# A change to a kernel

A Trainium2 kernel in raw Bass. Each change is traced through the code before it is run; then its result is given, and at the end why.

## The inputs

From the reference program:

~~~python
kernel_name = 'mk_seq_preln_d2_jaxref_r8_10c911'
~~~

The reference program's inputs, by name, type and shape:

~~~text
L0_attn_x: float32 [16, 512, 128]
L0_attn_Wq: float32 [128, 128]
L0_attn_Wk: float32 [128, 128]
L0_attn_Wv: float32 [128, 128]
L0_ffn_w_gate: int32 [384, 128]
L0_ffn_w_up: int32 [384, 128]
L0_ffn_w_down: int32 [128, 384]
L1_attn_mask: int32 [2, 256]
L1_attn_Wq: float32 [128, 128]
L1_attn_Wk: float32 [128, 128]
L1_attn_Wv: float32 [128, 128]
L1_attn_gq: float32 [8]
L1_attn_bq: float32 [8]
L1_attn_gk: float32 [8]
L1_attn_bk: float32 [8]
L1_attn_Wo: float32 [128, 128]
L1_attn_bo: float32 [128]
L1_ffn_norm_w: float32 [128]
L1_ffn_router_w: float32 [128, 8]
L1_ffn_w1: float32 [8, 128, 256]
L1_ffn_w3: float32 [8, 128, 256]
L1_ffn_w2: float32 [8, 256, 128]
~~~

## The kernel

This version passes the check below. Parts that the changes do not touch are left out, as marked.

~~~python
from contextlib import ExitStack
import concourse.bass as bass
from concourse import mybir
F32 = mybir.dt.float32
BF16 = mybir.dt.bfloat16
I32 = mybir.dt.int32
U32 = mybir.dt.uint32
ALU = mybir.AluOpType
ACT = mybir.ActivationFunctionType
X_AXIS = mybir.AxisListType.X
P = 128
BATCHES, SEQ, DIM = 16, 512, 128
TILES = SEQ // P
HEADS, HD = 16, 8
# ... lines 15 to 17 left out
EXPERTS, FF, LOOPS = 8, 256, 2
# ... lines 19 to 21 left out
def due(count):
    return not isinstance(count, int) or count > 0
def at_most(count, total):
    return min(count, total) if isinstance(count, int) else count
# ... lines 26 to 29 left out
        self.eng, self.sem, self.start, self.n = eng, sem, start, 0
    def link(self, ins):
        self.n += 1
        ins.then_inc(self.sem, 1)
        self.eng.wait_ge(self.sem, self.start + self.n)
# ... lines 35 to 57 left out
class Norm:
# ... lines 59 to 66 left out
    def part(self, e, g, s):
# ... lines 68 to 71 left out
        if s < self.GROUP:
            b = self.GROUP * g + s
            e.wait_ge(self.l0_added, 2 * (b + 1))
            for t in range(TILES):
                last = e.bn_stats(stats[:, TILES * s + t, :], tile_of(self.x, TILES * b + t))
            if s == self.GROUP - 1:
                last.then_inc(self.chain, 1)
# ... lines 79 to 106 left out
    def apply(self, e, dst, b):
        g, at = b // self.GROUP, TILES * (b % self.GROUP)
        for i in range(TILES):
            last = e.tensor_scalar(dst[:, i, :], tile_of(self.x, TILES * b + i), self.mean[:, g % 2, at + i:at + i + 1],
                                   self.rstd[:, g % 2, at + i:at + i + 1], ALU.subtract, ALU.mult)
        return last
# ... lines 113 to 129 left out
def load_chunk(sp, x, x_dram, x_in, k):
    own = slice(CHUNK * k, CHUNK * k + CHUNK)
    sp.dma_start(x[:, own, :], x_dram[:, own, :]).then_inc(x_in[k], 16)
def setup(nc, x, w, sides, ints, tri, kept, center, packed, heads, x_in, x_dram):
    L0 = 3
    n_mats = len(sides)
    with ExitStack() as ctx:
        raw = ctx.enter_context(nc.sbuf_tensor("raw", [P, n_mats, P], F32))
        rawi = ctx.enter_context(nc.sbuf_tensor("rawi", [P, 3 * len(ints), P], I32))
        rawf = ctx.enter_context(nc.sbuf_tensor("rawf", [P, 3 * len(ints), P], F32))
        ps = ctx.enter_context(nc.psum_tensor("ps_setup", [P, 2 + len(ints), 512], F32))
        def sem(name):
            return ctx.enter_context(nc.semaphore(name))
# ... lines 143 to 145 left out
        block = ctx.enter_context(nc.Block())
        @block.sync
        def _(sp):
            load_chunk(sp, x, x_dram, x_in, 0)
            for k, (_, src) in enumerate(sides):
                sp.dma_start(raw[:, k, :], src).then_inc(first_in if k < L0 else second_in, 16)
            for k in range(1, EARLY_CHUNKS):
                load_chunk(sp, x, x_dram, x_in, k)
        @block.gpsimd
        def _(pool):
            for m in (w["ident"], w["identb"]):
                last = pool.memset(m[:, :], 0.0)
            last.then_inc(const, 1)
            pool.wait_ge(const, 1)
            for m in (w["ident"], w["identb"]):
                last = pool.affine_select(out=m[:, :], in_=m[:, :], compare_op=ALU.not_equal, fill=1.0, base=0,
                                          pattern=[[-1, P]], channel_multiplier=1)
            last.then_inc(const, 1)
# ... lines 164 to 167 left out
            for m in (w["mask"], w["identx"], w["corner"], w["cornerx"]):
                last = pool.memset(m[:, :], 0.0)
# ... lines 170 to 185 left out
        @block.tensor
# ... lines 187 to 201 left out
        def placed(copy, k):
# ... lines 203 to 210 left out
            elif k in heads:
# ... lines 212 to 217 left out
        @block.scalar
# ... lines 219 to 228 left out
        @block.vector
        def _(dve):
# ... lines 231 to 237 left out
            for t in range(CHUNK):
                last = dve.bn_stats(center["stats"][:, t, :], x[:, t, :])
            last.then_inc(stats_made, 1)
# ... lines 241 to 247 left out
class Opening:
# ... lines 249 to 255 left out
    def loads(self, sp):
        for k in range(EARLY_CHUNKS, CHUNKS):
            load_chunk(sp, self.x, self.x_dram, self.x_in, k)
        for dst, src in self.small:
            sp.dma_start(dst, src).then_inc(self.small_in, 16)
    def fills(self, dve):
        for k in (32, 96):
            last = dve.memset(self.kept["QT"][k:k + 32, :, :, :].rearrange("p a q t -> p (a q t)"), 0.0)
        last.then_inc(self.rows_set, 1)
        for t in range(CHUNK, BATCHES * TILES):
            if t % CHUNK == 0:
                dve.wait_ge(self.x_in[t // CHUNK], 16)
            last = dve.bn_stats(self.center["stats"][:, t, :], self.x[:, t, :])
        last.then_inc(self.stats_made, 1)
# ... lines 270 to 272 left out
        for k, m in enumerate(self.deep):
            last = dve.tensor_reduce(self.wsum[:, k, :, :], m.rearrange("p (g e c) -> p g c e", e=HD, c=8), X_AXIS, ALU.add)
            if k == 0:
                last.then_inc(self.centered, 1)
        c.link(last)
# ... lines 278 to 281 left out
IT = 8
GROUPS = BATCHES * TILES // IT
# ... lines 284 to 289 left out
    c.link(dve.tensor_tensor(dst, key, best.unsqueeze(2).to_broadcast([P, IT, EXPERTS]), ALU.is_equal))
class Lead:
    ZT, SCRATCH, SENT = 14464, 15488, 3
    def __init__(self, sb, sem, x, w, rows_in):
        self.x, self.w, self.rows_in = x, w, rows_in
        self.xn, self.z = sb("xn", [P, IT, DIM], F32), sb("z", [P, IT, DIM], F32)
        self.sel = sb("sel", [P, 2, IT, EXPERTS], F32)
        self.at, self.weight, self.scat = sb("at", [P, 2, IT], F32), sb("weight", [P, 2, IT], F32), sb("scat", [P, 2, IT], I32)
        self.run_sum, self.region, self.falling = (sb(k, [P, EXPERTS], F32) for k in ("run_sum", "region", "falling"))
        self.upper, self.ones = sb("upper", [P, P], BF16), sb("ones", [P, P], BF16)
        self.const, self.chain = sem("const"), sem("chain")
        self.z_ready, self.xn_ready, self.scat_ready = sem("z_ready"), sem("xn_ready"), sem("scat_ready")
        self.t_made, self.t_used, self.r_made = sem("t_made"), sem("t_used"), sem("r_made")
# ... lines 303 to 309 stand in the diff
        self.psR = ps[:, 2, 0:IT * EXPERTS].rearrange("p (t e) -> p t e", e=EXPERTS)
        self.psK = ps[:, 2, IT * EXPERTS:(2 * IT + 1) * EXPERTS].rearrange("p (t e) -> p t e", e=EXPERTS)
        at, self.m = self.SCRATCH, {}
        for name in ("mean", "diff", "m2", "var", "rstd", "tmp", "mx", "tot", "both", "best", "second", "e2"):
            self.m[name] = big[:, at:at + IT]
            at += IT
        for name in ("lg", "sh", "sh2", "pr", "key", "slots"):
            self.m[name] = big[:, at:at + IT * EXPERTS].rearrange("p (t e) -> p t e", e=EXPERTS)
            at += IT * EXPERTS
        self.m["stats"] = big[:, at:at + 6 * IT].rearrange("p (t k) -> p t k", k=6)
        at += 6 * IT
        self.m["val"] = big[:, at:at + 2 * IT].rearrange("p (a t) -> p a t", a=2)
# ... lines 322 to 368 left out
    def vector(self, dve, off, u, x_added):
# ... lines 370 to 377 left out
        if (off, u) == (0, 0):
# ... lines 379 to 385 left out
            xs = self.x[:, 0:IT, :]
            for t in range(IT):
                last = dve.bn_stats(stats[:, t, :], xs[:, t, :])
            c.link(last)
# ... lines 390 to 399 left out
            c.link(dve.tensor_tensor(self.z[:, :, :], xs, each_row(mean), ALU.subtract))
# ... lines 401 to 405 left out
            dve.tensor_tensor(self.xn[:, :, :], self.z[:, :, :], each_row(rstd), ALU.mult).then_inc(self.xn_ready, 1)
# ... lines 407 to 432 left out
            dve.wait_ge(self.exp_ready, 1)
            c.link(dve.tensor_reduce(m["tot"], m["pr"], X_AXIS, ALU.add))
            c.link(dve.reciprocal(val[:, 0, :], m["tot"]))
            dve.wait_ge(self.e2_ready, 1)
            c.link(dve.tensor_tensor(val[:, 1, :], m["e2"], val[:, 0, :], ALU.mult))
            c.link(dve.scalar_tensor_tensor(m["both"], val[:, 0, :], 1e-9, val[:, 1, :], ALU.add, ALU.add))
            c.link(dve.reciprocal(m["both"], m["both"]))
            c.link(dve.tensor_tensor(self.weight[:, :, :], val, m["both"].unsqueeze(1).to_broadcast([P, 2, IT]), ALU.mult))
    def scatter(self, pool, i):
        if i == 0:
            pool.wait_ge(self.zeroed, 16 * STEPS)
            pool.wait_ge(self.xn_ready, 1)
# ... lines 445 to 451 stand in the diff
        self.signals = signals
def attention(nc, ctx, tag, ps, shared, x, w, kept, center, causal, after=None, opening=None, lead_pass=None):
    scale = 1.0 if causal else float(DIM) ** -0.5
    lead, split_lead = 2, 1 if causal else 2
    if True:
        def sb(name, shape, dt):
            return ctx.enter_context(nc.sbuf_tensor(tag + name, shape, dt))
        def sem(name):
            return ctx.enter_context(nc.semaphore(tag + name))
        S1, S2, O, M = (0, 1, 2), (3, 4, 5), 6, (7,)
        widths = [SEQ - P * i if causal else SEQ for i in range(TILES)]
        if causal:
# ... lines 464 to 473 left out
        xn, xnT, turnedT, rest, slots = (shared[k] for k in ("xn", "xnT", "turnedT", "rest", "slots"))
# ... lines 475 to 538 left out
        def read_before(g, r, use):
            for k in range(4 * r + use - len(M), 4 * r + use - 33, -len(M)):
                sem_, count, live = read_of(g, k // 4, k % 4)
                if live:
                    return sem_, count
            return None, 0
        def sync(sp, steps):
            def step(g, r):
                n, b, qd = 8 * g + r, 2 * g + r // 4, r % 4
                par = (r // 4) % 2
                if within(n - 1, STEPS):
                    own, q0 = ((r - 1) // 4) % 2, 2 * ((r - 1) % 4)
                    sp.wait_ge(mt_used, n)
                    for k in range(2):
                        sp.dma_start(QT[64 * k + 48:64 * k + 51, own, q0:q0 + 2, :], mrows[24 * k:24 * k + 24, (r - 1) % 2, :])\
                          .then_inc(m_placed, 16)
                if qd == 2 and within(b + 1, BATCHES):
                    for half in range(2):
                        for a, tile in ((0, QT), (1, KT)):
                            if half == 0:
                                if late and b == -1 and a == 0:
                                    sp.wait_ge(late.rows_set, 1)
                                sp.wait_ge(written[a], 32 * (b + 2))
                            pairs = slice(4 * half, 4 * half + 4)
                            for k in range(2):
                                sp.dma_start(tile[64 * k:64 * k + 48, 1 - par, pairs, :].rearrange("p q t -> p (q t)"),
                                             spread[1 - par, k, a].rearrange("s (e q) t -> (s e) q t", e=HD)[:, pairs, :]
                                             .rearrange("p q t -> p (q t)")).then_inc(filled[half], 16)
                if qd == (1 if causal else 3) and within(b + split_lead, BATCHES):
                    for a in range(2):
                        sp.wait_ge(parts_ready, 2 * (b + split_lead) + a + 1)
                        for k in range(2):
                            sp.dma_start(spread[(par + split_lead) % 2, k, a].rearrange("s p t -> p s t"),
# ... lines 572 to 574 left out
        def tensor(pe, steps, us=range(16)):
            def step(g, r):
                n, b, qd = 8 * g + r, 2 * g + r // 4, r % 4
                par = (r // 4) % 2
                def s1(k):
# ... lines 580 to 585 left out
                    elif after and k == 1:
# ... lines 587 to 630 left out
                def misc_free(use):
                    sem_, count = read_before(g, r, use)
                    if due(count):
                        pe.wait_ge(sem_, count)
                    elif after:
# ... lines 636 to 657 left out
                def passing(use):
# ... lines 659 to 663 left out
                    if qd == 0 and use == 3 and within(b + lead, BATCHES):
                        misc_free(use)
                        pe.wait_ge(xn_ready, b + lead + 1)
                        turned(use, lambda t: xn[:, t, :]).then_inc(xt_made, 1)
# ... lines 668 to 686 left out
                for u in us:
# ... lines 688 to 696 left out
                    elif u % 4 == 0:
# ... lines 698 to 702 left out
        def scalar(act, steps, us=range(16)):
            def step(g, r):
                n, b, qd = 8 * g + r, 2 * g + r // 4, r % 4
                par = (r // 4) % 2
                for u in us:
# ... lines 708 to 744 left out
                    if causal and qd == 0 and within(b + 1, BATCHES) and u in (2, 10):
# ... lines 746 to 749 left out
                        elif after:
# ... lines 751 to 767 left out
        def vector(dve, steps, us=range(16)):
            def step(g, r):
# ... lines 770 to 774 left out
                for u in us:
# ... lines 776 to 794 left out
                    if qd in (1, 3) and within(b - 1, BATCHES) and u == 14:
# ... lines 796 to 798 left out
                        sums = misc(r, 3).rearrange("p (m o c) -> p m o c", o=2, c=16)
                        c.link(dve.reciprocal(rec[:, :, :], sums[:, :, :, HD]))
# ... lines 801 to 803 left out
                        elif due(k - 3):
# ... lines 805 to 846 left out
        def gpsimd(pool, steps):
            def step(g, r):
# ... lines 849 to 863 left out
                if qd == 0 and within(b + lead, BATCHES):
                    if late and b + lead == CHUNK // TILES:
                        pool.wait_ge(late.centered, 1)
                    if after and b + lead in after.center_groups:
                        pool.wait_ge(after.centered, 1 + after.center_groups.index(b + lead))
# ... lines 869 to 875 left out
                    c.link(pool.tensor_tensor(xn[:, :, :], x[:, bass.ds(4 * (b + lead), TILES), :], mean, ALU.add))
                    pool.tensor_tensor(xn[:, :, :], xn[:, :, :], rstd, ALU.mult).then_inc(xn_ready, 1)
                def split(a):
# ... lines 879 to 882 left out
                    elif after:
# ... lines 884 to 895 left out
                if not causal and qd in (1, 3) and within(b - 1, BATCHES):
                    pool.wait_ge(fin_chain, 2 * (2 * (b - 1) + qd // 2 + 1))
                    cs = slice(64 * (qd // 2), 64 * (qd // 2) + 64)
                    xs = x[:, bass.ds(4 * (b - 1), TILES), cs]
                    pool.tensor_tensor(xs, xs, ao[:, 1 - par, :, cs], ALU.add).then_inc(x_added, 1)
                if causal and qd == 3 and within(b - 2, BATCHES):
                    pool.wait_ge(g_used, 2 * (b - 2) + 2)
                    xs = x[:, bass.ds(4 * (b - 2), TILES), :]
                    pool.tensor_tensor(xs, xs, proj[:, :, :], ALU.add).then_inc(x_added, 1)
# ... lines 905 to 911 left out
                if causal and within(n - 2, STEPS):
                    for i, last in ((0, 8), (1, 9), (2, 10), (3, 11)):
                        pool.wait_ge(exp_done, SLOTS * (n - 2) + last + 1)
# ... lines 915 to 930 left out
def swiglu_int(nc, ctx, ps, shared, x, w, center, before):
# ... lines 932 to 934 left out
    def sb(name, shape, dt):
        return ctx.enter_context(nc.sbuf_tensor("ffn_" + name, shape, dt))
    def sem(name):
        return ctx.enter_context(nc.semaphore("ffn_" + name))
    norm = Norm(sb, sem, x, before["x_added"])
    xn, xnT, sg = sb("xn", [P, TILES, DIM], F32), shared["ffn_xnT"], shared["ffn_sg"]
# ... lines 941 to 945 left out
    def tensor(pe, b, c):
# ... lines 947 to 969 left out
        if c == 1 and within(b + 1, BATCHES):
# ... lines 971 to 975 left out
            for t in range(TILES):
                mm = pe.transpose(ps[:, T, t * P:(t + 1) * P], xn[:, t, :], w["ident"][:, :])
# ... lines 978 to 991 left out
    def normed(dve, b):
        if due(b):
            dve.wait_ge(t_made, b)
        norm.apply(dve, xn, b).then_inc(xn_ready, 1)
    def vector(dve, b, c):
# ... lines 997 to 1006 left out
        if c == 1 and within(b - 1, BATCHES):
            dve.wait_ge(d_made, b)
            xs = x[:, bass.ds(4 * (b - 1), TILES), :]
            dve.tensor_tensor(xs, xs, ps[:, D[1 - r], :].rearrange("p (t d) -> p t d", d=DIM), ALU.add)\
               .then_inc(x_added, 1)
        if c == 2 and within(b - 1, BATCHES):
            dve.wait_ge(x_added, b)
            for t in range(TILES):
                k = TILES * (b - 1) + t
                last = dve.bn_stats(center["stats"][:, bass.ds(k, 1), :].rearrange("p a k -> p (a k)"), tile_of(x, k))
            last.then_inc(stats_made, 1)
            if b in CENTER_GROUPS[1:] + (BATCHES,):
                n = (CENTER_GROUPS[1:] + (BATCHES,)).index(b)
# ... lines 1020 to 1024 left out
def middle(nc, x, w, sides0, sides1, kept, center, rows_in, big, lead_pass, load_experts, opening):
    with ExitStack() as ctx:
        def sb(name, shape, dt):
            return ctx.enter_context(nc.sbuf_tensor("mid_" + name, shape, dt))
        def sem(name):
            return ctx.enter_context(nc.semaphore("mid_" + name))
        ps = ctx.enter_context(nc.psum_tensor("mid_ps", [P, 8, 512], F32))
        blank = sb("blank", [P, 512], F32)
        blanked, zeroed = sem("blanked"), sem("zeroed")
        shared = {k: sb(k, *v) for k, v in {
            "xn": ([P, TILES, DIM], F32), "xnT": ([P, 2, SEQ], F32), "turnedT": ([P, 2, SEQ], F32), "rest": ([P, 2, SEQ], F32),
# ... lines 1036 to 1039 left out
        for k, rows in (("ffn_xnT", lead_pass.xn), ("ffn_sg", lead_pass.z)):
            shared[k] = rows[:, :, :].rearrange("p (a t) d -> p a (t d)", a=2)
        lead_pass.place(big, ps, zeroed)
        spare, at = shared["PT"], 2 * 4 * P * TILES * (TILES + 1) // 2
        for k, n in (("qk", 2 * SEQ), ("squares", 2 * SEQ), ("gvar", P), ("grs", P), ("gtmp", P), ("aoT", SEQ), ("proj", SEQ),
                     ("thrown", 3 * SEQ // 2)):
            shared[k] = spare[:, at:at + n]
            at += n
        for k in ("qk", "squares"):
            shared[k] = shared[k].rearrange("p (a t) -> p a t", a=2)
        shared["proj"] = shared["proj"].rearrange("p (t d) -> p t d", d=DIM)
        shared["thrown"] = shared["thrown"].bitcast(BF16).rearrange("p (k t) -> p k t", k=3)
        first = attention(nc, ctx, "l0_", ps, shared, x, sides0, kept, center, causal=False, opening=opening)
        one = first.signals
        ffn = swiglu_int(nc, ctx, ps, shared, x, w, center, one)
        after = After(one, ffn.signals)
# ... lines 1056 to 1062 stand in the diff
                program(eng, (k // 4 - LEAD_IN,), range(4 * (k % 4), 4 * (k % 4) + 4))
        @block.sync
        def _(sp):
            late.loads(sp)
            first.sync(sp, range(-8, 0))
            sp.wait_ge(blanked, 1)
            for n in range(STEPS):
                first.sync(sp, (n,))
                own = slice(1024 * (n // 4), 1024 * (n // 4) + 1024)
                whole = rows_in[n % 4][own, :].rearrange("(p r) d -> p (r d)", p=P).rearrange("p (r n) -> p r n", n=512)
                sp.dma_start(whole, blank[:, :].unsqueeze(1).to_broadcast([P, 2, 512])).then_inc(zeroed, 16)
            first.sync(sp, range(STEPS, STEPS + 4))
            sp.wait_ge(late.small_in, 16 * len(w["small"]))
            second.sync(sp, range(-8, STEPS + 8))
            sp.wait_ge(zeroed, 16 * STEPS)
            sp.wait_ge(second.signals["av_done"], STEPS)
            load_experts(sp)
        @block.tensor
# ... lines 1081 to 1097 left out
        @block.scalar
# ... lines 1099 to 1111 left out
        @block.vector
# ... lines 1113 to 1138 left out
        @block.gpsimd
# ... lines 1140 to 1145 left out
def experts(nc, x, z, w13, w2, w_in, out_done, lead, w, tri, ins, out, rows_in):
    CHUNKS = 4
    SIDES = (LOOPS + 1) * GROUPS
    RING, HELD = 8, 8
    TURN, MULT, LAG = 6, 2, 8
    BANKS = 3
    STAGES, TABLES = 21, 8
    sizes = [1] + [2] * (GROUPS - 1) + [1]
    UNITS = len(sizes)
    first_of = [sum(sizes[:u]) for u in range(UNITS)]
    tiles_in = [2 * IT * n + EXPERTS - 1 for n in sizes]
    base_of = [sum(tiles_in[:u]) for u in range(UNITS + 1)]
    N = base_of[UNITS]
    PACK = 8
    words_in = [-(-n // PACK) for n in tiles_in]
# ... lines 1161 to 1167 stand in the diff
                 "g19 g20 g21 g22 g23").split()
    def length(k):
# ... lines 1170 to 1175 stand in the diff
        return k >= GROUPS
    def unit_at(n):
        return max(u for u in range(UNITS) if base_of[u] <= n)
    def stored_by(u, s):
        return 16 * sum(1 for n in range(base_of[u + 1]) if n % RING == s)
    with ExitStack() as ctx:
        def sb(name, shape, dt):
            return ctx.enter_context(nc.sbuf_tensor("moe_" + name, shape, dt))
        def sem(name):
            return ctx.enter_context(nc.semaphore("moe_" + name))
        rows_out = [nc.dram_tensor(f"rows_out{u}", [tiles_in[u] * P, DIM], F32, kind="Internal").ap() for u in range(UNITS)]
        ps = ctx.enter_context(nc.psum_tensor("moe_ps", [P, 8, 512], F32))
        GU, XHY, T, R = (0, 1, 2), (3, 4, 5), 6, 7
# ... lines 1189 to 1202 left out
        sums = sb("sums", [1, max(words_in)], F32)
        row_of = sb("row_of", [1, N], I32)
        keep_sel = sb("keep_sel", [P, GROUPS, 2, IT, EXPERTS], F32)
        keep_at = sb("keep_at", [P, GROUPS, 2, IT], F32)
        keep_w = sb("keep_w", [P, LOOPS, 2, GROUPS * IT], F32)
        scat_idx = sb("scat_idx", [P, LOOPS, 2, GROUPS * IT], I32)
        gat_idx = sb("gat_idx", [P, LOOPS, 2, GROUPS * IT], I32)
# ... lines 1210 to 1213 left out
        xn = sb("xn", [P, 3, IT, DIM], F32)
# ... lines 1215 to 1232 left out
        last_t = sb("last_t", [P, EXPERTS], F32)
        pair = sb("pair", [P, EXPERTS, EXPERTS], F32)
        passed = sb("passed", [1, MOST, EXPERTS], F32)
        shares = sb("shares", [1, MOST, EXPERTS], F32)
        tab = sb("tab", [1, 4, MOST], F32)
        move = sb("move", [P, EXPERTS], F32)
        moved = sb("moved", [P, 2 * IT, EXPERTS], F32)
        moved_by = sb("moved_by", [P, 2 * IT], F32)
        rows_made = sem("rows_made")
        l_made, l_copied = sem("l_made"), sem("l_copied")
        x_loaded = [sem(f"x_loaded{s}") for s in range(RING)]
        y_stored = [sem(f"y_stored{s}") for s in range(RING)]
# ... lines 1245 to 1252 stand in the diff
        sel_ready, k_made = lead.sel_ready, lead.k_made
        def tiles_of(k):
            return IT * (k % GROUPS)
        def sel_of(k):
            return lead.sel[:, :, :, :] if k == 0 else keep_sel[:, k % GROUPS, :, :, :]
        def at_of(k):
            return lead.at[:, :, :] if k == 0 else keep_at[:, k % GROUPS, :, :]
        def weight_of(k, a, t):
            if k == 0:
                return lead.weight[:, a, t:t + 1]
            return keep_w[:, k // GROUPS, a, tiles_of(k) + t:tiles_of(k) + t + 1]
        def rows_of(k):
            return lead.z[:, :, :] if k % GROUPS == 0 else z[:, tiles_of(k):tiles_of(k) + IT, :]
        def run(tile, side, behind):
            for k in range(1, EARLY):
                for s in range(STAGES + TABLES):
                    side(k, s)
            for n in range(N + LAG + 1 + behind):
                tile(n)
                for k, s in sides(n - behind):
                    side(k, s)
            for k in range(EARLY + len(begin), SIDES):
                for s in range(STAGES + TABLES):
# ... lines 1276 to 1282 stand in the diff
                u = unit_at(n)
# ... lines 1284 to 1290 stand in the diff
                sp.dma_start(xin[:, n % RING, :], rows_in[u % CHUNKS][bass.ds(row, P), :]).then_inc(x_loaded[n % RING], 16)
        @block.tensor
        def _(pe):
            held = [pe.alloc_register(f"expert{k}") for k in range(HELD)]
            word = pe.alloc_register("word")
            def expert(v):
                return pe.snap(held[v % HELD], min_val=0, max_val=EXPERTS - 1)
            def hold(n):
                u = unit_at(n)
                c, i = divmod(n - base_of[u], PACK)
                if i == 0:
                    pe.reg_load(word, words[0:1, word_of[u] + c:word_of[u] + c + 1])
                pe.reg_mov(held[n % HELD], (pe.snap(word, min_val=0, max_val=EXPERTS ** PACK - 1) >> (3 * i)) & (EXPERTS - 1))
# ... lines 1304 to 1337 left out
            def side(k, s):
                if not routes(k):
                    return
                if s in (5, 6):
                    a = s - 5
                    if gathers(k):
                        pe.wait_ge(added, k - GROUPS + 1)
# ... lines 1345 to 1348 left out
                    for t in range(4):
                        mm = pe.transpose(ps[:, T, t * P:(t + 1) * P], rows_of(k)[:, 4 * a + t, :], w["ident"][:, :])
# ... lines 1351 to 1374 left out
        @block.scalar
        def _(act):
# ... lines 1377 to 1396 left out
            def side(k, s):
                if routes(k):
                    if s in (5, 6):
                        a = s - 5
                        if k >= 1:
                            act.wait_ge(r_made, k)
                        act.wait_ge(t_made, 2 * k + a + 1)
                        act.activation(zT[:, 4 * P * a:4 * P * (a + 1)], ps[:, T, :], ACT.Copy,
                                       scale=w["norm_w"][:, 0:1]).then_inc(t_used, 1)
                    if s == 9:
                        act.wait_ge(l_made, k)
                        act.activation(lT[:, :], ps[:, T, 0:2 * P], ACT.Copy).then_inc(l_copied, 1)
                    if s == 15:
                        act.wait_ge(shifted, k + 1)
# ... lines 1411 to 1422 stand in the diff
            for i in range(lead.SENT, 2 * IT):
                lead.scatter(pool, i)
            def scatter(k):
                loop, t0, u = k // GROUPS, tiles_of(k), unit_of[k]
                pool.wait_ge(xn_ready, k + 1)
# ... lines 1428 to 1436 stand in the diff
                for s in range(RING):
                    pool.wait_ge(y_stored[s], stored_by(u, s))
                if k >= GROUPS + 3:
# ... lines 1440 to 1448 stand in the diff
                else:
                    gather(int(name[1:]))
        @block.vector
        def _(dve):
            c = Chain(dve, lead.chain, lead.linked.n)
            dve.wait_ge(lead.const, 3)
            dve.tensor_copy(iota_f[:, :], iota_i[:, :])
            dve.memset(selb[:, IT, :], 0.0)
            dve.memset(coded[:, :, :], 0.0)
            dve.memset(router[:, EXPERTS:COLS], 0.0)
            dve.tensor_copy(router[:, 0:EXPERTS], w["router"][:, :])
            for i in range(PACK):
                last = dve.memset(places[:, :, i:i + 1], float(EXPERTS ** i))
            c.link(last)
# ... lines 1463 to 1468 left out
                v = n - LAG
                if is_tile(v):
                    if is_tile(n - TURN) and not is_tile(n - MULT):
                        dve.wait_ge(h_copied, n - TURN + 1)
                    dve.wait_ge(step_done, n + 1)
                    if v >= RING:
                        dve.wait_ge(y_stored[v % RING], 16 * (v // RING))
                    dve.tensor_copy(y[:, v % RING, :], ps[:, XHY[n % BANKS], Y:Y + DIM]).then_inc(y_ready, 1)
            def over(t):
                return t[:, :].unsqueeze(2).to_broadcast([P, IT, EXPERTS])
            def each_row(t):
                return t.unsqueeze(2).to_broadcast([P, t.shape[1], DIM])
# ... lines 1481 to 1488 stand in the diff
            def bn(src):
                for t in range(IT):
                    last = dve.bn_stats(stats[:, t, :], src[:, t, :])
                return last
            def moments():
                even, odd = stats[:, :, 1], stats[:, :, 4]
                dve.tensor_tensor(mean[:, :], even, odd, ALU.add)
                dve.tensor_tensor(m2[:, :], stats[:, :, 2], stats[:, :, 5], ALU.add)
                c.link(dve.tensor_tensor(diff[:, :], even, odd, ALU.subtract))
                dve.tensor_scalar(mean[:, :], mean[:, :], 0.5, None, ALU.mult)
                dve.tensor_scalar(m2[:, :], m2[:, :], 1.0 / DIM, None, ALU.mult)
                c.link(dve.scalar_tensor_tensor(diff[:, :], diff[:, :], 0.25, diff[:, :], ALU.mult, ALU.mult))
                c.link(dve.tensor_tensor(var[:, :], m2[:, :], diff[:, :], ALU.add))
            def side(k, s):
# ... lines 1503 to 1520 stand in the diff
                        moments()
                        c.link(dve.tensor_tensor(ms[:, :], mean[:, :], mean[:, :], ALU.mult))
                        c.link(dve.scalar_tensor_tensor(var[:, :], var[:, :], 1e-6, ms[:, :], ALU.add, ALU.add))
                else:
                    if s == 0:
                        c.link(bn(xs))
                    if s == 1:
                        moments()
                        c.link(dve.tensor_scalar(m2[:, :], var[:, :], 1e-5, None, ALU.add))
                    if s == 2:
                        rsqrt_seed(c, rstd[:, :], m2[:, :])
                        cubic_root(c, rstd[:, :], m2[:, :], tmp[:, :])
# ... lines 1533 to 1535 left out
                    if s == 4:
                        c.link(dve.tensor_tensor(var[:, :], var[:, :], rstd[:, :], ALU.mult))
                        c.link(dve.tensor_tensor(zs, xs, each_row(mean[:, :]), ALU.subtract))
                        dve.tensor_tensor(zs, zs, each_row(rstd[:, :]), ALU.mult).then_inc(z_ready, 1)
                        dve.wait_ge(z_ready, k + 1)
                    if s == 5:
                        c.link(dve.tensor_tensor(var[:, :], var[:, :], rstd[:, :], ALU.mult))
                        c.link(dve.tensor_scalar(var[:, :], var[:, :], 1e-6, None, ALU.add))
                if not routes(k):
                    return
                if s == 6:
                    rsqrt_seed(c, rstd[:, :], var[:, :])
                    cubic_root(c, rstd[:, :], var[:, :], tmp[:, :])
                if s == 7:
                    cubic_step(c, rstd[:, :], tmp[:, :])
                if s == 8:
# ... lines 1552 to 1558 stand in the diff
                        last.then_inc(xn_ready, 1)
                        dve.wait_ge(xn_ready, k + 1)
                sel = sel_of(k)
                if s == 12:
                    dve.wait_ge(r_made, k + 1)
                    c.link(dve.tensor_tensor(lg[:, :, :], psR, over(rstd), ALU.mult))
                    c.link(dve.tensor_reduce(mx[:, :], lg[:, :, :], X_AXIS, ALU.max))
                    dve.tensor_tensor(sh[:, :, :], lg[:, :, :], over(mx), ALU.subtract).then_inc(shifted, 1)
                if s == 13:
                    choose(c, sel[:, 0, :, :], lg[:, :, :], mx[:, :], key[:, :, :], best[:, :], falling[:, :])
                if s == 14:
                    dve.wait_ge(shifted, k + 1)
                    c.link(dve.scalar_tensor_tensor(sh2[:, :, :], sel[:, 0, :, :], -3.4e38, sh[:, :, :], ALU.mult, ALU.add))
# ... lines 1572 to 1582 left out
                if s == 18:
                    c.link(dve.scalar_tensor_tensor(both[:, :], val[:, 0, :], 1e-9, val[:, 1, :], ALU.add, ALU.add))
                    c.link(dve.reciprocal(both[:, :], both[:, :]))
                    dve.tensor_tensor(keep_w[:, k // GROUPS, :, t0:t0 + IT], val[:, :, :],
# ... lines 1587 to 1592 left out
                if s == 20:
# ... lines 1594 to 1597 left out
                    dve.tensor_copy(scat_idx[:, k // GROUPS, :, t0:t0 + IT], where).then_inc(scat_ready, 1)
# ... lines 1599 to 1601 left out
            def make_tables(u, part):
                count, n_it, n_tiles = run_sum[:, :], sizes[u], tiles_in[u]
                ht, n_words = IT * n_it, words_in[u]
                full_u, passed_u, shares_u = full[:, :, 0:ht], passed[:, 0:n_tiles, :], shares[:, 0:n_tiles, :]
                expert, before, live, row = (tab[:, a, 0:n_tiles] for a in range(4))
                def per(t, n, k=P):
                    return t.unsqueeze(1).to_broadcast([k, n, EXPERTS])
                if part == 0:
                    c.link(dve.tensor_scalar(full_u, iota_f[:, 0:ht].unsqueeze(1).to_broadcast([P, EXPERTS, ht]),
                                             float(P), None, ALU.mult))
                    c.link(dve.tensor_tensor(full_u, count.unsqueeze(2).to_broadcast([P, EXPERTS, ht]), full_u, ALU.is_gt))
# ... lines 1613 to 1626 left out
                if part == 4:
# ... lines 1628 to 1630 left out
                    c.link(dve.tensor_scalar(row, expert, float(CAP), None, ALU.mult))
                    c.link(dve.tensor_tensor(row, row, before, ALU.add))
                if part == 5:
                    own = slice(base_of[u], base_of[u] + n_tiles)
                    dve.tensor_tensor(row_of[0:1, own], row, live, ALU.mult)
# ... lines 1636 to 1638 left out
                    c.link(dve.tensor_reduce(sums[:, 0:n_words], weighted[:, 0:n_words, :], X_AXIS, ALU.add))
                    dve.tensor_copy(words[0:1, word_of[u]:word_of[u + 1]], sums[:, 0:n_words]).then_inc(rows_made, 1)
                    dve.wait_ge(rows_made, u + 1)
                if 6 <= part < 6 + n_it:
                    k = first_of[u] + part - 6
                    t0 = tiles_of(k)
# ... lines 1645 to 1647 left out
                    last = dve.tensor_tensor(gat_idx[:, k // GROUPS, :, t0:t0 + IT], at_of(k),
                                             moved_by[:, :].rearrange("p (a t) -> p a t", a=2), ALU.add)
                    if part == 5 + n_it:
                        last.then_inc(tables, 1)
                        dve.wait_ge(tables, u + 1)
                    else:
                        c.link(last)
# ... lines 1655 to 1657 left out
def two_layers(nc, ins, out):
    with ExitStack() as ctx:
        def sb(name, shape, dt):
            return ctx.enter_context(nc.sbuf_tensor(name, shape, dt))
# ... lines 1662 to 1680 left out
        for m, (q, k) in (("gain", ("L1_attn_gq", "L1_attn_gk")), ("offset", ("L1_attn_bq", "L1_attn_bk"))):
            for at in range(0, P, 64):
                for a, name in enumerate((q, k)):
                    w["small"].append((w[m][at:at + 64, a:a + 1], ins[name].unsqueeze(1).to_broadcast([HD, 8])))
# ... lines 1685 to 1690 left out
        rows_in = [nc.dram_tensor(f"rows_in{a}", [EXPERTS * 16 * P, DIM], F32, kind="Internal").ap() for a in range(4)]
        big = sb("big", [P, 2 * 4 * TILES * SEQ], F32)
        lead_pass = Lead(lambda name, shape, dt: sb("lead_" + name, shape, dt),
                         lambda name: ctx.enter_context(nc.semaphore("lead_" + name)), x, w, rows_in)
        w_in, out_done = ctx.enter_context(nc.semaphore("w_in")), ctx.enter_context(nc.semaphore("out_done"))
# ... lines 1696 to 1700 left out
        def load_experts(sp):
            sp.dma_start(w13[:, :, 0:FF], ins["L1_ffn_w1"].rearrange("e d f -> d e f")).then_inc(w_in, 16)
            sp.dma_start(w13[:, :, FF:2 * FF], ins["L1_ffn_w3"].rearrange("e d f -> d e f")).then_inc(w_in, 16)
            for e in range(EXPERTS):
                sp.dma_start(w2[:, e, :, :], ins["L1_ffn_w2"][e].rearrange("(c f) d -> f c d", f=P)).then_inc(w_in, 16)
        with ExitStack() as both:
# ... lines 1707 to 1711 left out
            center = {
                "stats": both.enter_context(nc.sbuf_tensor("center_stats", [P, BATCHES * TILES, 6], F32)),
                "nmean": both.enter_context(nc.sbuf_tensor("center_nmean", [P, BATCHES * TILES], F32)),
                "rstd": both.enter_context(nc.sbuf_tensor("center_rstd", [P, BATCHES * TILES], F32)),
                "var": both.enter_context(nc.sbuf_tensor("center_var", [P, BATCHES * TILES], F32)),
                "diff": both.enter_context(nc.sbuf_tensor("center_diff", [P, BATCHES * TILES], F32)),
            }
            kept = {k: both.enter_context(nc.sbuf_tensor(k, *v)) for k, v in shapes.items()}
            x_in = [both.enter_context(nc.semaphore(f"x_in{k}")) for k in range(8)]
            small_in = both.enter_context(nc.semaphore("small_in"))
# ... lines 1722 to 1729 left out
        experts(nc, x, z, w13, w2, w_in, out_done, lead_pass, w, tri, ins, out.rearrange(rows, p=P), rows_in)
# ... lines 1731 to 1748 left out
~~~

## The check

Each version is built for the chip and then run in the instruction-level simulator with its race detector on. The run must end, and the outputs must be finite and agree with the reference within bounds. A version can fail by a data race, a semaphore race, a deadlock, NaN or inf, wrong values, a read of memory that it has not written, or a refusal by the build. The simulator fills memory that was never written with NaN and refuses most reads of bytes that still belong to an earlier tile.

## Change 1, to the kernel above

~~~diff
--- before.py
+++ after.py
@@ -303,7 +303,7 @@
         self.shifted, self.second_ready = sem("shifted"), sem("second_ready")
         self.exp_ready, self.e2_ready = sem("exp_ready"), sem("e2_ready")
         self.sel_ready, self.k_made = sem("sel_ready"), sem("k_made")
-        self.scattered = [sem(f"scattered{a}") for a in range(3)]
+        self.scattered = sem("scattered")
     def place(self, big, ps, zeroed):
         self.zT, self.zeroed = big[:, self.ZT:self.ZT + IT * P], zeroed
         self.psT = [ps[:, a, :] for a in range(2)]
@@ -445,7 +445,7 @@
             pool.wait_ge(self.scat_ready, 1)
         a, t = divmod(i, IT)
         pool.indirect_dma_start(self.rows_in[0], bass.IndirectOffsetOnAxis(ap=self.scat[:, a, t:t + 1], axis=0),
-                                self.xn[:, t, :], None).then_inc(self.scattered[0], 16)
+                                self.xn[:, t, :], None).then_inc(self.scattered, 16)
 class Stage:
     def __init__(self, sync, tensor, scalar, vector, gpsimd, **signals):
         self.sync, self.tensor, self.scalar, self.vector, self.gpsimd = sync, tensor, scalar, vector, gpsimd
@@ -1056,7 +1056,7 @@
         second = attention(nc, ctx, "l1_", ps, shared, x, sides1, kept, center, causal=True, after=after, lead_pass=lead_pass)
         late = one["late"]
         LEAD_IN, ENTER = 8, 4
-        block = ctx.enter_context(nc.Block())
+        block = ctx.enter_context(nc.Block(no_gpsimd_drain=True))
         def lead_in(eng, program, b, c):
             k = 3 * (b - ENTER) + c
             if 0 <= k < 4 * LEAD_IN:
@@ -1161,7 +1161,7 @@
     word_of = [sum(words_in[:u]) for u in range(UNITS + 1)]
     HT, MOST = IT * max(sizes), max(tiles_in)
     unit_of = [max(u for u in range(UNITS) if first_of[u] <= k) for k in range(LOOPS * GROUPS)]
-    EARLY = 2
+    EARLY, FLIGHT = 2, 4
     begin = {2: 0, 3: 10, 4: 22, 5: 36, 6: 49, 7: 62, 8: 78, 9: 97, 10: 117, 11: 137, 12: 158, 13: 179, 14: 200, 15: 224,
              16: 256, 17: 270, 18: 286, 19: 308, 20: 325}
     transfers = ("s1 s2 s3 g8 s4 s5 s6 g9 s7 g10 s8 g11 s9 g12 s10 g13 s11 g14 s12 g15 s13 g16 s14 g17 s15 g18 "
@@ -1170,6 +1170,8 @@
         return 14 if k < GROUPS else 20 if k < LOOPS * GROUPS else 8
     def sides(n):
         return [(k, s) for k, at in begin.items() for s in range(STAGES + TABLES) if at + s * length(k) // STAGES == n]
+    def landed_by(name, a, t):
+        return 16 * ((2 * IT * transfers.index(name) + IT * a + t) // FLIGHT + 1)
     def routes(k):
         return k < LOOPS * GROUPS
     def gathers(k):
@@ -1245,8 +1247,8 @@
         step_done, x_copied = sem("step_done"), sem("x_copied")
         sg_ready, h_ready = sem("sg_ready"), sem("h_ready")
         h_copied, y_ready = sem("h_copied"), sem("y_ready")
-        gathered = [sem(f"gathered{a}") for a in range(3)]
-        scattered, added, tables, x_done = lead.scattered, sem("added"), sem("tables"), sem("x_done")
+        landed = [sem(f"landed{f}") for f in range(FLIGHT)]
+        scattered, added, tables, x_half = lead.scattered, sem("added"), sem("tables"), sem("x_half")
         xn_ready, z_ready, scat_ready = lead.xn_ready, lead.z_ready, lead.scat_ready
         t_made, t_used, r_made = lead.t_made, lead.t_used, lead.r_made
         shifted, second_ready, exp_ready, e2_ready = lead.shifted, lead.second_ready, lead.exp_ready, lead.e2_ready
@@ -1276,7 +1278,7 @@
                     side(k, s)
         def is_tile(v):
             return 0 <= v < N
-        block = ctx.enter_context(nc.Block())
+        block = ctx.enter_context(nc.Block(no_gpsimd_drain=True))
         @block.sync
         def _(sp):
             for n in range(N):
@@ -1284,7 +1286,11 @@
                 if n == base_of[u]:
                     sp.wait_ge(rows_made, u + 1)
                     for k in range(first_of[u], first_of[u] + sizes[u]):
-                        sp.wait_ge(scattered[k % 3], 16 * 2 * IT * (k // 3 + 1))
+                        if k == 0:
+                            sp.wait_ge(scattered, 16 * 2 * IT)
+                        else:
+                            for f in range(FLIGHT):
+                                sp.wait_ge(landed[f], landed_by(f"s{k}", 1, IT - FLIGHT + f))
                 row = sp.value_load(row_of[0:1, n:n + 1], min_val=0, max_val=EXPERTS * CAP - P)
                 if n >= RING:
                     sp.wait_ge(step_done, n - RING + 1)
@@ -1411,12 +1417,19 @@
                         act.activation(pr[:, :, :], sh[:, :, :], ACT.Exp).then_inc(exp_ready, 1)
                         act.wait_ge(second_ready, k + 1)
                         act.activation(e2[:, :], second[:, :], ACT.Exp).then_inc(e2_ready, 1)
+                elif s in (4, 5) and k == SIDES - 1:
+                    t = tiles_of(k) + IT // 2 * (s - 4)
+                    if s == 4:
+                        act.wait_ge(x_half, 1)
+                    else:
+                        act.wait_ge(added, k - GROUPS + 1)
+                    act.dma_start(out[:, t:t + IT // 2, :], x[:, t:t + IT // 2, :]).then_inc(out_done, 16)
                 elif s == 5:
                     t = tiles_of(k)
-                    act.wait_ge(x_done, k - LOOPS * GROUPS + 1)
+                    act.wait_ge(added, k - GROUPS + 1)
                     act.dma_start(out[:, t:t + IT, :], x[:, t:t + IT, :]).then_inc(out_done, 16)
             run(tile, side, 1)
-            act.wait_ge(out_done, 16 * GROUPS)
+            act.wait_ge(out_done, 16 * (GROUPS + 1))
         @block.gpsimd
         def _(pool):
             pool.iota(iota_i[:, :], [[1, MOST]], base=0, channel_multiplier=0).then_inc(lead.const, 1)
@@ -1428,9 +1441,12 @@
                 pool.wait_ge(scat_ready, k + 1)
                 for a in range(2):
                     for t in range(IT):
+                        count = landed_by(f"s{k}", a, t)
+                        if count > 16:
+                            pool.wait_ge(landed[t % FLIGHT], count - 16)
                         pool.indirect_dma_start(rows_in[u % CHUNKS],
                                                 bass.IndirectOffsetOnAxis(ap=scat_idx[:, loop, a, t0 + t:t0 + t + 1], axis=0),
-                                                xn[:, k % 3, t, :], None).then_inc(scattered[k % 3], 16)
+                                                xn[:, k % 3, t, :], None).then_inc(landed[t % FLIGHT], 16)
             def gather(k):
                 loop, t0, u = k // GROUPS - 1, tiles_of(k), unit_of[k - GROUPS]
                 pool.wait_ge(tables, u + 1)
@@ -1440,9 +1456,10 @@
                     pool.wait_ge(added, k - GROUPS - 2)
                 for a in range(2):
                     for t in range(IT):
+                        pool.wait_ge(landed[t % FLIGHT], landed_by(f"g{k}", a, t) - 16)
                         pool.indirect_dma_start(yg[:, k % 3, a, t, :], None, rows_out[u],
                                                 bass.IndirectOffsetOnAxis(ap=gat_idx[:, loop, a, t0 + t:t0 + t + 1], axis=0))\
-                            .then_inc(gathered[k % 3], 16)
+                            .then_inc(landed[t % FLIGHT], 16)
             for name in transfers:
                 if name[0] == "s":
                     scatter(int(name[1:]))
@@ -1481,8 +1498,9 @@
             def each_tile(t, n=IT):
                 return t.unsqueeze(1).to_broadcast([P, n, EXPERTS])
             def add_rows(k, a, t0):
+                sums = rows_of(k) if routes(k) else x[:, tiles_of(k):tiles_of(k) + IT, :]
                 for t in range(t0, t0 + IT // 2):
-                    row = rows_of(k)[:, t, :]
+                    row = sums[:, t, :]
                     last = dve.scalar_tensor_tensor(row, yg[:, k % 3, a, t, :], weight_of(k - GROUPS, a, t), row,
                                                     ALU.mult, ALU.add)
                 return last
@@ -1503,18 +1521,25 @@
                 t0 = tiles_of(k)
                 xs, zs = x[:, t0:t0 + IT, :], rows_of(k)
                 if gathers(k):
+                    if s == 0 and not routes(k):
+                        c.link(dve.tensor_tensor(xs, xs, zs, ALU.add))
+                    if s == 0 and k < SIDES - 1:
+                        for f in range(FLIGHT):
+                            dve.wait_ge(landed[f], landed_by(f"g{k}", 1, IT - FLIGHT + f))
+                    if s < 4 and k == SIDES - 1:
+                        for f in range(FLIGHT):
+                            dve.wait_ge(landed[f], landed_by(f"g{k}", s // 2, IT // 2 * (s % 2) + f))
                     if s == 0:
-                        dve.wait_ge(gathered[k % 3], 16 * 2 * IT * ((k - GROUPS) // 3 + 1))
                         add_rows(k, 0, 0)
                     if s == 1:
                         c.link(add_rows(k, 0, IT // 2))
                     if s == 2:
-                        add_rows(k, 1, 0)
+                        last = add_rows(k, 1, 0)
+                        if k == SIDES - 1:
+                            last.then_inc(x_half, 1)
                     if s == 3:
                         add_rows(k, 1, IT // 2).then_inc(added, 1)
                         dve.wait_ge(added, k - GROUPS + 1)
-                    if s == 4 and not routes(k):
-                        dve.tensor_tensor(xs, xs, zs, ALU.add).then_inc(x_done, 1)
                     if s == 4 and routes(k):
                         c.link(bn(zs))
                     if s == 5 and routes(k):
@@ -1552,7 +1577,11 @@
                     c.link(newton(c, rstd[:, :], var[:, :], tmp[:, :]))
                 if s in (9, 10):
                     if s == 9 and k >= 3:
-                        dve.wait_ge(scattered[k % 3], 16 * 2 * IT * (k // 3))
+                        if k == 3:
+                            dve.wait_ge(scattered, 16 * 2 * IT)
+                        else:
+                            for f in range(FLIGHT):
+                                dve.wait_ge(landed[f], landed_by(f"s{k - 3}", 1, IT - FLIGHT + f))
                     own = slice(IT // 2 * (s - 9), IT // 2 * (s - 8))
                     last = dve.tensor_tensor(xn[:, k % 3, own, :], zs[:, own, :], each_row(rstd[:, own]), ALU.mult)
                     if s == 10:
~~~

### Trace

1. Hunks in order.
- `Lead.scattered` becomes one semaphore instead of three.
- `Lead.scatter` increments it by 16.
- The block of `middle` takes `no_gpsimd_drain=True`.
- `FLIGHT = 4` is added, with `landed_by(name, a, t)`.
- `gathered` and `x_done` go; `landed[0..3]` and `x_half` come.
- The block of `experts` takes `no_gpsimd_drain=True`.
- Sync waits on `scattered` for k = 0 and on `landed` otherwise.
- Scalar splits the last output DMA in two, waits on `added` and `x_half`, and ends on `16 * (GROUPS + 1)`.
- Pool scatters and gathers wait for and increment `landed[t % FLIGHT]`.
- `add_rows` adds into x for k ≥ 16.
- Vector `side` waits on `landed`; the x + z addition moves from s = 4 to s = 0.
- The reuse wait for `xn[:, k % 3]` changes.

2. The counting. `GROUPS` is 64 // 8 = 8, `SIDES` is 24, and `transfers` holds s1..s15 and g8..g23, 31 names. The transfer number is j = 16·index + 8a + t, and j % 4 = t % 4 because 16 and 8 divide by 4. First trips: s1, t = 0..3 give j = 0..3 and count 16, so `if count > 16` skips the wait. t = 4 gives 32 and waits for `landed[0] >= 16`. Middle: g8 has index 3, a = 0, t = 0, j = 48, count 208, wait 192; s1 to s3 put exactly 12 increments of 16 on that semaphore. Last: g23, a = 1, t = 7, j = 495, count 16·124 = 1984, wait 1968. The values match.

3. Can two DMAs in flight fill one `landed` count together? The Trainium skill's DMA page warns that a shared semaphore's partial increments can let a wait pass early. Here each issue follows `pool.wait_ge(landed[t % FLIGHT], count - 16)`, where count - 16 is the full total of every earlier DMA on that semaphore. Only one DMA per semaphore is ever open. A waiter at `landed_by(...)` is therefore met by that DMA's last part alone.

4. `scattered` does carry sixteen lead scatters with no waits between them, three from `middle` and `range(lead.SENT, 2 * IT)` from `experts`. Both of its waits ask for 16·2·8 = 256, the grand total, and nothing increments it further. A full total cannot be met early.

5. Sync. Unit 0 has k = 0 and waits for 256. Unit 1 has k = 1, 2; for s2, index 1, t = 4 + f gives j = 28 + f and count 16·8 = 128 on each semaphore, the end of s2. Unit 8 has k = 15: s15 has index 24, count 16·100 = 1600. The source rows are covered. Since issues on each semaphore are chained, these totals cover every DMA of the named transfer.

6. Could the new ordering close a cycle? g8 waits for `tables` of unit 0 and for that unit's stores; unit 0's source rows need only lead scatters, already issued, and its last stores also wait behind the first tiles of unit 1. Unit 1 needs s1 and s2, ahead of g8. Unit 2 needs s4, after g8, and the replaced waits also needed s4 issued from the same program order. A `landed` wait in the Pool stream depends only on DMAs already issued, and those need no later engine action.

7. `xn` reuse at s = 9. k = 3 waits for the lead total. k = 4 waits for s1's end, 64 on each semaphore, slot 1 having been read by s1. k = 15 waits for s12, slot 0. Every waited scatter is issued ahead of s{k}, so the wait does not depend on s{k}, and once it is met the slot is free.

8. Gather reads. For k = 8..22, s = 0 waits at t = 4 + f with a = 1, the end of g{k}. For k = 23: s = 0 waits a = 0, t = 0..3; s = 1, t = 4..7; s = 2, a = 1, t = 0..3; s = 3, t = 4..7. These are exactly the rows that `add_rows` reads at each s. Slot reuse in `yg` is still held by `added, k - GROUPS - 2`: g11 needs 1, from k = 8, after which slot 2 is free.

9. Values for k ≥ 16. The former form added both gathers to z and then z to x. Now `c.link(dve.tensor_tensor(xs, xs, zs, ALU.add))` makes x + z first, and `sums` is x's slice, so the same terms arrive in another fp32 order. z of side k - 8 was finished before its `added` wait on Vector. For k = 16 `rows_of` gives `lead.z`, the tile updated by k = 8. Does s = 0 race with s = 1? They touch rows 0..3 and 4..7; s = 1 links its last instruction before s = 2 returns to rows 0..3. The local `sums` in `add_rows` shadows the table tensor only inside that function, so `make_tables` is unaffected.

10. Output. k = 23 starts at tile 56. Scalar s = 4 waits for `x_half`, raised by the last addition of s = 2, after both additions to rows 56..59, then stores them. s = 5 waits for `added >= 16`; sides 8..23 give 16 increments. Sides 16..22 wait for 9..15 and store eight tiles each. Stores: 7 + 2 = 9, and 16·9 = 144 is the final wait. The `elif` order puts the k = 23 arm ahead of `elif s == 5`, so no store is doubled. The DMA of rows 56..59 is disjoint from s = 3's writes to 60..63.

11. The drain flag on `middle`. The Pool's closing additions write x from `proj`: `pool.tensor_tensor(xs, xs, proj[:, :, :], ALU.add)`. Could Vector in `experts` read x, or reuse freed memory, before they finish? Vector starts with `dve.wait_ge(lead.const, 3)`, and the `iota` of the new block increments that semaphore on completion. The skill's GPSIMD page says an instruction completes only when all eight cores are done, each starting N+1 after its share of N, so iota's completion implies the additions are done. Whether iota is the third increment rests on lines left out. Work of the other engines on x, z and freed scratch mostly descends from Vector signals. The three open lead scatters read `lead_xn` and `lead_scat`, which outlive the block. The end of the middle Pool program is left out.

12. The drain flag on `experts`. The last Pool work is g23, all of whose DMAs Vector waited for before `added` reached 16, on which Scalar's last store depends. Nothing of the Pool remains open there.

13. Weighing. Counts, reuse waits and output totals agree, and no certain fault appears. The riskiest access is Vector's use of x after the undrained middle block; `dve.wait_ge(lead.const, 3)` with the iota increment closes it as far as the printed lines show. A race at that boundary is the remaining possibility. The forecast is a pass.

Verdict before the run: it passes the check (chance of passing: 80 in 100).

### Result

The version passed the check. It also gave the right result on a Trainium2 chip.

## Why change 1 passed

A near version failed with a semaphore race:

~~~text
SemaphoreRace: Pool (I-48410) waits for semaphore $114 lead_scattered0 >= 208, which can be met by Pool (I-27267) (incremented it to 16), Pool (I-27270) (incremented it to 32), Pool (I-27273) (incremented it to 48), Pool (I-48369) (incremented it to 64), Pool (I-48372) (incremented it to 80), Pool (I-48375) (incremented it to 96), Pool (I-48378) (incremented it to 112), Pool (I-48381) (incremented it to 128), Pool (I-48384) (incremented it to 144), Pool (I-48387) (incremented it to 160), Pool (I-48390) (incremented it to 176), Pool (I-48393) (incremented it to 192), Pool (I-48396) (incremented it to 208) and also by Pool (I-48369) (incremented it to 64), Pool (I-48372) (incremented it to 80) [cut]
~~~

From that version to this one (the hunks that bear on the fault; 4 others are left out):

~~~diff
--- before.py
+++ after.py
@@ -304,5 +304,5 @@
         self.exp_ready, self.e2_ready = sem("exp_ready"), sem("e2_ready")
         self.sel_ready, self.k_made = sem("sel_ready"), sem("k_made")
-        self.scattered = [sem(f"scattered{a}") for a in range(3)]
+        self.scattered = sem("scattered")
     def place(self, big, ps, zeroed):
         self.zT, self.zeroed = big[:, self.ZT:self.ZT + IT * P], zeroed
@@ -446,5 +446,5 @@
         a, t = divmod(i, IT)
         pool.indirect_dma_start(self.rows_in[0], bass.IndirectOffsetOnAxis(ap=self.scat[:, a, t:t + 1], axis=0),
-                                self.xn[:, t, :], None).then_inc(self.scattered[0], 16)
+                                self.xn[:, t, :], None).then_inc(self.scattered, 16)
 class Stage:
     def __init__(self, sync, tensor, scalar, vector, gpsimd, **signals):
@@ -1171,4 +1171,6 @@
     def sides(n):
         return [(k, s) for k, at in begin.items() for s in range(STAGES + TABLES) if at + s * length(k) // STAGES == n]
+    def landed_by(name, a, t):
+        return 16 * ((2 * IT * transfers.index(name) + IT * a + t) // FLIGHT + 1)
     def routes(k):
         return k < LOOPS * GROUPS
@@ -1246,6 +1248,5 @@
         sg_ready, h_ready = sem("sg_ready"), sem("h_ready")
         h_copied, y_ready = sem("h_copied"), sem("y_ready")
-        gathered = [sem(f"gathered{a}") for a in range(3)]
-        last_rows = [sem(f"last_rows{a}") for a in range(4)]
+        landed = [sem(f"landed{f}") for f in range(FLIGHT)]
         scattered, added, tables, x_half = lead.scattered, sem("added"), sem("tables"), sem("x_half")
         xn_ready, z_ready, scat_ready = lead.xn_ready, lead.z_ready, lead.scat_ready
@@ -1431,9 +1436,4 @@
             for i in range(lead.SENT, 2 * IT):
                 lead.scatter(pool, i)
-            FLIGHT = 4
-            landed = [(scattered[0], 16 * (i + 1)) for i in range(2 * IT)]
-            def after_landing():
-                signal, count = landed[-FLIGHT]
-                pool.wait_ge(signal, count)
             def scatter(k):
                 loop, t0, u = k // GROUPS, tiles_of(k), unit_of[k]
@@ -1442,9 +1442,10 @@
                 for a in range(2):
                     for t in range(IT):
-                        after_landing()
-                        landed.append((scattered[k % 3], 16 * (2 * IT * (k // 3) + IT * a + t + 1)))
+                        count = landed_by(f"s{k}", a, t)
+                        if count > 16:
+                            pool.wait_ge(landed[t % FLIGHT], count - 16)
                         pool.indirect_dma_start(rows_in[u % CHUNKS],
                                                 bass.IndirectOffsetOnAxis(ap=scat_idx[:, loop, a, t0 + t:t0 + t + 1], axis=0),
-                                                xn[:, k % 3, t, :], None).then_inc(scattered[k % 3], 16)
+                                                xn[:, k % 3, t, :], None).then_inc(landed[t % FLIGHT], 16)
             def gather(k):
                 loop, t0, u = k // GROUPS - 1, tiles_of(k), unit_of[k - GROUPS]
@@ -1456,12 +1457,8 @@
                 for a in range(2):
                     for t in range(IT):
-                        after_landing()
-                        if k == SIDES - 1:
-                            landed.append((last_rows[2 * a + 2 * t // IT], 16 * (t % (IT // 2) + 1)))
-                        else:
-                            landed.append((gathered[k % 3], 16 * (2 * IT * ((k - GROUPS) // 3) + IT * a + t + 1)))
+                        pool.wait_ge(landed[t % FLIGHT], landed_by(f"g{k}", a, t) - 16)
                         pool.indirect_dma_start(yg[:, k % 3, a, t, :], None, rows_out[u],
                                                 bass.IndirectOffsetOnAxis(ap=gat_idx[:, loop, a, t0 + t:t0 + t + 1], axis=0))\
-                            .then_inc(last_rows[2 * a + 2 * t // IT] if k == SIDES - 1 else gathered[k % 3], 16)
+                            .then_inc(landed[t % FLIGHT], 16)
             for name in transfers:
                 if name[0] == "s":
~~~

The place most easily broken is Pool's in-flight limit, because a DMA adds its 16 in parts and several open DMAs on one semaphore can jointly meet a partial count. The rule is on the Trainium skill's DMA page, and the message applies it.

In the near version, `landed` began as sixteen entries on `scattered[0]`. The first scatter of s1 waited on `landed[-FLIGHT]`, which is 16·13 = 208. The sixteen lead scatters (three issued in `middle`, thirteen in `experts`) had no waits between them, so all could be open. Increments of later ones could stand in for an earlier one. The message names this wait, `lead_scattered0 >= 208`, with thirteen increments and an alternative set, cut short.

In the passing version, no one waits for part of `scattered`. Both waits ask for `16 * 2 * IT` = 256, its whole total. Every later scatter and gather of Pool goes to `landed[t % FLIGHT]`. After the first on each semaphore, it is issued only behind `count - 16`, the sum of all earlier DMAs there. For g8, a = 0, t = 0 that is 192, from twelve DMAs. At most one DMA per semaphore is therefore open, and each wait has one possible set of increments. The readers' waits, such as 128 on each semaphore for s2, use the same function `landed_by`.

The trace in hindsight. The forecast was right. Steps 3 and 4 decided it: one open DMA per `landed` semaphore, and only the full total of 256 on `scattered`. Recounted: 31 transfers; g8 waits for 192; g23 ends at 1984; s2 at 128; s15 at 1600; s1 at 64; the final output wait is 144. 

Step 11 rested on left-out lines: whether `iota` gives the third increment of `lead.const`, and how the Pool program of `middle` ends. The pass settles, for the check, its doubt about a race at the undrained boundary, but does not show which line orders it. The reordered addition in step 9 stayed within the bounds.

To carry over. When a change limits DMAs in flight through shared semaphores, check that each wait's count equals the sum of every DMA that can be issued on that semaphore before the count is reached. A wait for 208 with sixteen unordered DMAs open is a race, while 256 is not.
